# A change to a kernel

A Trainium2 kernel in Tile. Each change is traced through the code before it is run; then its result is given, and at the end why.

## The inputs

From the reference program:

~~~python
kernel_name = 'mk_flamingo_gated_d1_seqx_r4_5f5b74'
~~~

The reference program's inputs, by name, type and shape:

~~~text
x: float32 [4, 512, 512]
ctx_2048: float32 [4, 1024, 512]
g_xattn: float32 [1]
g_ffn: float32 [1]
L0_xattn_Wq: float32 [512, 512]
L0_xattn_bq: float32 [512]
L0_xattn_Wkv: float32 [512, 1024]
L0_xattn_bkv: float32 [1024]
L0_xattn_Wp: float32 [512, 512]
L0_xattn_bp: float32 [512]
L0_ffn_w1: float32 [2048, 512]
L0_ffn_b1: float32 [2048]
L0_ffn_ln_g: float32 [2048]
L0_ffn_ln_b: float32 [2048]
L0_ffn_w2: float32 [512, 2048]
L0_ffn_b2: float32 [512]
~~~

## The kernel

This version passes the check below. Parts that the changes do not touch are left out, as marked.

~~~python
import math
from collections import defaultdict
from contextlib import ExitStack
from functools import partial
import concourse.bass as bass
import concourse.tile as tile
from concourse import mybir
from concourse._compat import with_exitstack
from concourse.masks import make_identity
F32 = mybir.dt.float32
BF16 = mybir.dt.bfloat16
F16 = mybir.dt.float16
I16 = mybir.dt.int16
U8 = mybir.dt.uint8
I32 = mybir.dt.int32
AF = mybir.ActivationFunctionType
ALU = mybir.AluOpType
AX = mybir.AxisListType
PSUM = bass.MemoryType.PSUM
DRAM = bass.MemoryType.DRAM
P = 128
EPS = 1e-5
MAGIC = 12582912.0
LN255 = math.log(255.0)
INT_STEP = 2.0**-24
@with_exitstack
def flamingo_kernel(
    ctx: ExitStack,
    tc: tile.TileContext,
    x: bass.AP,
    cond: bass.AP,
    g_xattn: bass.AP,
    g_ffn: bass.AP,
    wq: bass.AP,
    bq: bass.AP,
    wkv: bass.AP,
    bkv: bass.AP,
    wp: bass.AP,
    bp: bass.AP,
    w1: bass.AP,
    b1: bass.AP,
    ln_g: bass.AP,
    ln_b: bass.AP,
    w2: bass.AP,
    b2: bass.AP,
    out: bass.AP,
):
    nc = tc.nc
    x = x.flatten_outer_dims()
    cond = cond.flatten_outer_dims()
    out = out.flatten_outer_dims()
    NQ, C = x.shape
    NK = cond.shape[0]
    H, HD = 16, 32
    INNER = w1.shape[0]
    QT, KT, CC, IC = NQ // P, NK // P, C // P, INNER // P
    HPG = P // HD
    NG = H // HPG
    QSCALE = 1.0 / math.sqrt(HD)
    def row(v, width):
        return v.rearrange("(a w) -> a w", a=1).broadcast_to([P, width])
    keep = ctx.enter_context(tc.tile_pool(name="keep", bufs=1))
    dram = ctx.enter_context(tc.tile_pool(name="dram", bufs=1, space=DRAM))
    ident = keep.tile([P, P], F32, name="ident")
    make_identity(nc, ident)
    ident_b = keep.tile([P, P], BF16, name="ident_b")
    nc.vector.tensor_copy(ident_b, ident)
    ones = keep.tile([P, P], F32, name="ones")
    nc.vector.memset(ones, 1.0)
    eps = keep.tile([P, 1], F32, name="eps")
    nc.vector.memset(eps, EPS)
    c128 = keep.tile([P, 1], F32, name="c128")
    nc.vector.memset(c128, 128.0)
    ln255 = keep.tile([P, 1], F32, name="ln255")
    nc.vector.memset(ln255, LN255)
    tg1 = keep.tile([P, 1], F32, name="tg1")
    nc.sync.dma_start(tg1, row(g_xattn, 1))
    tg2 = keep.tile([P, 1], F32, name="tg2")
    nc.sync.dma_start(tg2, row(g_ffn, 1))
    nc.scalar.activation(tg1, tg1, AF.Tanh)
    nc.scalar.activation(tg2, tg2, AF.Tanh)
    sq = keep.tile([P, QT, H], F32, name="sq")
    nsq = keep.tile([P, QT, H], F32, name="nsq")
    sv = keep.tile([P, NG], F32, name="sv")
    isv = keep.tile([P, NG], F32, name="isv")
    bv = keep.tile([P, NG], F32, name="bv")
    rowsum = keep.tile([P, QT, H], F32, name="rowsum")
    KB = 512
    q4d = dram.tile([NQ, HPG * C], BF16, name="q4d")
    k4d = dram.tile([NK // HPG, HPG * C], BF16, name="k4d")
    skd = dram.tile([H, NK], F32, name="skd")
    VB = 4
    cTd = [dram.tile([P, CC, VB * P], F32, name=f"cTd{n}") for n in range(KT // VB)]
    vtd = [dram.tile([P, NK], F32, name=f"vtd{g}") for g in range(NG)]
    TG = 4
    ods = [dram.tile([C, TG * P], F32, name=f"od{n}") for n in range(QT // TG)]
    w1q = dram.tile([INNER, C], BF16, name="w1q")
    w2q = dram.tile([C, INNER], F16, name="w2q")
    ws = keep.tile([P, 2], F32, name="ws")
    iws = keep.tile([P, 2], F32, name="iws")
    def rstd_of(pool, var, scale=1.0):
        r = pool.tile([P, 1], F32, tag="rstd", name="rstd")
        nc.scalar.activation(r, var, AF.Sqrt, bias=eps, scale=scale)
        nc.vector.reciprocal(r, r)
        return r
    def stats_of(pool, t, n):
        st = pool.tile([P, n // 512, nc.vector.BN_STATS_DIM], F32, tag=f"st{n}", name="st")
        for i in range(n // 512):
            nc.vector.bn_stats(st[:, i, :], t[:, i * 512 : (i + 1) * 512])
        mv = pool.tile([P, nc.vector.BN_AGGR_DIM], F32, tag="mv", name="mv")
        nc.vector.bn_aggr(mv, st)
        return mv
    def round_to(dst, src):
        nc.vector.tensor_scalar(dst, src, MAGIC, MAGIC, ALU.add, ALU.subtract)
    NR = 9
    wp_sb = keep.tile([P, CC, C], F32, name="wp_sb")
    vecs = {}
    for name in ("bp", "b2"):
        vecs[name] = keep.tile([P, C], F32, name=f"{name}_sb")
    b1r = keep.tile([NR, INNER], BF16, name="b1r")
    def load_for_ffn(pool):
        nc.gpsimd.dma_start(wp_sb, wp.rearrange("(c p) n -> p c n", p=P))
        for name, v, tg in (("bp", bp, tg1), ("b2", b2, tg2)):
            nc.gpsimd.dma_start(vecs[name], row(v, C))
            nc.gpsimd.tensor_scalar(vecs[name], vecs[name], tg, 0.0, ALU.mult, ALU.add)
        bf = pool.tile([1, INNER], F32, tag="wt", name="bf")
        nc.gpsimd.dma_start(bf, b1.rearrange("(a w) -> a w", a=1))
        for n in range(3):
            part = pool.tile([1, INNER], BF16, tag="wi", name="part")
            nc.gpsimd.tensor_copy(part, bf)
            if n < 2:
                nc.gpsimd.tensor_tensor(bf, bf, part, ALU.subtract)
            for a in range(3):
                nc.gpsimd.dma_start(b1r[3 * a + n : 3 * a + n + 1, :], part)
    def key_tile(n):
        a, b = divmod(n, HPG)
        return (a // HPG * HPG + b) * HPG + a % HPG
    at_tile = {key_tile(n): n for n in range(KT)}
    right = partial(tc.tile_pool, side="right")
    flex = ctx.enter_context(right(name="flex", bufs=1))
    vqp = ctx.enter_context(right(name="vq", bufs=2))
    ah = ctx.enter_context(right(name="ah", bufs=2))
    fs = ctx.enter_context(tc.tile_pool(name="fs", bufs=2))
    def view(t, at, shape, dtype):
        n = math.prod(shape) * mybir.dt.size(dtype)
        v = t[:, at : at + n].bitcast(dtype)
        return v.rearrange("p (a b) -> p a b", a=shape[0]) if len(shape) == 2 else v
    KIB = 1024
    fx = flex.tile([P, 21 * KIB], U8, name="fx")
    class Ring:
        def __init__(self, *views):
            self.views, self.n = views, 0
        def next(self):
            self.n += 1
            return self.views[(self.n - 1) % len(self.views)]
    def ring(t, at, shape, dtype, n):
        size = math.prod(shape) * mybir.dt.size(dtype)
        return Ring(*(view(t, at + k * size, shape, dtype) for k in range(n)))
    vqs = {}
    heads = {}
    PIECES = 8
    def load_piece(h, n):
        if h not in heads:
            heads[h] = (
                ah.tile([P, 1, NK // HPG], BF16, name="kT"),
                ah.tile([P, NK], F32, name="skb"),
                ah.tile([P, 1, NQ], BF16, name="qT"),
            )
        kT, skb, qT = heads[h]
        if n in (2, 3):
            a = (n - 2) * NK // 2
            nc.sync.dma_start(
                skb[:, a : a + NK // 2],
                skd[h : h + 1, a : a + NK // 2].broadcast_to([P, NK // 2]),
            )
            return
        dst, src, n = (kT, k4d, n) if n < 2 else (qT, q4d, n - 4)
        a = n * KB
        nc.sync.dma_start_transpose(
            dst[:, :, a : a + KB], src[a : a + KB, h * P : (h + 1) * P]
        )
    def value_scale(g, vmx):
        nc.vector.tensor_reduce(
            sv[:, g : g + 1], vmx, AX.X, ALU.max, apply_absolute_value=True
        )
        nc.vector.tensor_scalar(
            sv[:, g : g + 1], sv[:, g : g + 1], 1.0 / 127.0, 1e-8, ALU.mult, ALU.max
        )
        nc.vector.reciprocal(isv[:, g : g + 1], sv[:, g : g + 1])
    def value_integers(vi, g, vt):
        nc.scalar.activation(vi, vt, AF.Identity, scale=isv[:, g : g + 1])
        return vi
    def values_by_key(vh, g, j, vi):
        nc.gpsimd.tensor_copy(vh, vi)
        if g not in vqs:
            vqs[g] = vqp.tile([P, KT, P], F16, name="vq")
        nc.sync.dma_start_transpose(vqs[g][:, j * VB : (j + 1) * VB, :], vh)
    def projection_step(g):
        nc.gpsimd.tensor_scalar(
            wp_sb[:, g, :], wp_sb[:, g, :], sv[:, g : g + 1], 1.0 / INT_STEP, ALU.mult, ALU.mult
        )
    def integers(pool, f, scale):
        f3 = f.rearrange("p (h d) -> p h d", d=HD)
        amax = pool.tile([P, H], F32, tag="amax", name="amax")
        nc.vector.tensor_reduce(amax, f3, AX.X, ALU.max, apply_absolute_value=True)
        nc.vector.tensor_scalar(scale, amax, 1.0 / 127.0, 1e-8, ALU.mult, ALU.max)
        inv = pool.tile([P, H], F32, tag="inv", name="inv")
        nc.vector.reciprocal(inv, scale)
        nc.vector.tensor_tensor(f3, f3, inv.unsqueeze(2).to_broadcast([P, H, HD]), ALU.mult)
    def transposed(t, psum, tT):
        pt = psum.tile([P, CC, P], F32, tag="tr", name="tr")
        for c in range(CC):
            nc.tensor.transpose(pt[:, c, :], t[:, c * P : (c + 1) * P], ident)
        nc.scalar.copy(tT, pt)
        return tT
    def values_weight(g):
        return wkv[:, C + g * P : C + (g + 1) * P].rearrange("(c p) n -> p c n", p=P)
    def heads3(ap):
        return ap.rearrange("p (h d) -> p h d", d=HD)
    with tc.tile_pool(name="pw", bufs=1) as pw, tc.tile_pool(
        name="pp", bufs=2
    ) as pp, tc.tile_pool(name="pl", bufs=3) as pl, tc.tile_pool(
        name="wr", bufs=2
    ) as wr, tc.tile_pool(name="ps", bufs=2, space=PSUM) as ps:
        WP = C // P
        wabs = pw.tile([P, 2, 2 * WP], F32, name="wabs")
        def weight_piece(n, i, mats):
            v = mats[n].rearrange("(a p) c -> p a c", p=P)
            k = v.shape[1] // WP
            return v[:, i * k : (i + 1) * k, :], k
        def piece_sum(j):
            n, i = divmod(j, WP)
            src, k = weight_piece(n, i, (w1, w2))
            wt = wr.tile([P, INNER], F32, name="wt")
            nc.scalar.dma_start(wt.rearrange("p (a c) -> p a c", a=k), src)
            for half in range(2):
                w_h = wt[:, half * INNER // 2 : (half + 1) * INNER // 2]
                at = 2 * i + half
                nc.scalar.activation(w_h, w_h, AF.Abs, accum_out=wabs[:, n, at : at + 1])
        def weight_scales():
            part = pw.tile([P, 2], F32, name="part")
            nc.vector.tensor_reduce(part, wabs, AX.X, ALU.add)
            tot = ps.tile([P, 2], F32, tag="mm", name="tot")
            nc.tensor.matmul(tot, ones, part, start=True, stop=True)
            nc.vector.tensor_scalar(ws, tot, 1.0 / (C * INNER), 1e-5, ALU.mult, ALU.max)
            nc.vector.reciprocal(iws, ws)
        def piece_ternary(j):
            n, i = divmod(j, WP)
            src, k = weight_piece(n, i, (w1, w2))
            dst, _ = weight_piece(n, i, (w1q, w2q))
            wt = wr.tile([P, INNER], F32, name="wt")
            nc.scalar.dma_start(wt.rearrange("p (a c) -> p a c", a=k), src)
            nc.gpsimd.tensor_scalar(wt, wt, iws[:, n : n + 1], MAGIC, ALU.mult, ALU.add)
            nc.gpsimd.tensor_scalar(wt, wt, -MAGIC, 1.0, ALU.add, ALU.mult)
            wi = wr.tile([P, INNER], (BF16, F16)[n], tag="wi", name="wi")
            nc.gpsimd.tensor_scalar(wi, wt, 1.0, -1.0, ALU.min, ALU.max)
            nc.scalar.dma_start(dst, wi.rearrange("p (a c) -> p a c", a=k))
        wk_sb = [pw.tile([P, C], F32, name=f"wk{c}_sb") for c in range(CC)]
        wv_sb = pw.tile([P, CC, P], F32, name="wv_sb")
        for c in range(CC):
            nc.scalar.dma_start(wk_sb[c], wkv[c * P : (c + 1) * P, :C])
        nc.scalar.dma_start(wv_sb, values_weight(0))
        bk_sb = pw.tile([P, C], F32, name="bk_sb")
        nc.gpsimd.dma_start(bk_sb, row(bkv[:C], C))
        nc.gpsimd.dma_start(bv, bkv[C:].rearrange("(g p) -> p g", p=P))
        wq_sb = pw.tile([P, CC, C], F32, name="wq_sb")
        nc.gpsimd.dma_start(wq_sb, wq.rearrange("(c p) n -> p c n", p=P))
        bq_sb = pw.tile([P, C], F32, name="bq_sb")
        nc.gpsimd.dma_start(bq_sb, row(bq, C))
        nc.vector.tensor_scalar(bq_sb, bq_sb, QSCALE, None, ALU.mult)
        def rows_by_group():
            return pp.tile([P, H, HPG, HD], BF16, name="rows4")
        skall = pw.tile([P, H, KT], F32, name="skall")
        vt = view(fx, 0, (KT // VB, VB * P), F32)
        vmx = pw.tile([P, KT // VB], F32, name="vmx")
        for t in range(KT):
            ct = pl.tile([P, C], F32, tag="in", name="ct")
            kt = key_tile(t)
            nc.sync.dma_start(ct, cond[kt * P : (kt + 1) * P, :])
            if t % VB == 0:
                cT = pp.tile([P, CC, VB * P], F32, name="cT")
            at = slice(t % VB * P, (t % VB + 1) * P)
            transposed(ct, ps, cT[:, :, at])
            kacc = ps.tile([P, C], F32, tag="mm", name="kacc")
            for c in range(CC):
                nc.tensor.matmul(
                    kacc, cT[:, c, at], wk_sb[c], start=(c == 0), stop=(c == CC - 1)
                )
            kf = pp.tile([P, C], F32, tag="f", name="kf")
            nc.vector.tensor_tensor(kf, kacc, bk_sb, ALU.add)
            integers(pp, kf, skall[:, :, kt])
            if t % HPG == 0:
                r4 = rows_by_group()
            round_to(r4[:, :, t % HPG, :], heads3(kf))
            if t % HPG == HPG - 1:
                j = t // HPG
                nc.sync.dma_start(
                    k4d[j * P : (j + 1) * P, :], r4.rearrange("p h r d -> p (h r d)")
                )
            if t % VB == VB - 1:
                j = t // VB
                nc.sync.dma_start(cTd[j], cT)
                vacc = ps.tile([P, VB * P], F32, tag="v", name="vacc")
                for c in range(CC):
                    nc.tensor.matmul(
                        vacc, wv_sb[:, c, :], cT[:, c, :], start=(c == 0), stop=(c == CC - 1)
                    )
                nc.scalar.activation(vt[:, j, :], vacc, AF.Identity, bias=bv[:, 0:1])
                nc.vector.tensor_reduce(
                    vmx[:, j : j + 1], vt[:, j, :], AX.X, ALU.max, apply_absolute_value=True
                )
            if 2 <= t < 18 and t % 2 == 0:
                piece_sum((t - 2) // 2)
            if t == 12:
                load_for_ffn(wr)
            if t == 20:
                weight_scales()
            if t >= 22 and t % 3 == 1:
                piece_ternary((t - 22) // 3)
        pt = ps.tile([P, CC, P], F32, tag="tr", name="skp")
        for c in range(CC):
            a = c * HPG
            nc.tensor.transpose(
                pt[:, c, :], skall[:, a : a + HPG, :].rearrange("p h t -> p (h t)"), ident
            )
        skT = pp.tile([P, CC, P], F32, tag="tT", name="skT")
        nc.scalar.copy(skT, pt)
        nc.sync.dma_start(skd.rearrange("(c a) (t n) -> (a t) c n", c=CC, n=P), skT)
        value_scale(0, vmx)
        for t in range(QT):
            xt = pl.tile([P, C], F32, tag="in", name="xt")
            nc.sync.dma_start(xt, x[t * P : (t + 1) * P, :])
            mv = stats_of(pp, xt, C)
            r = rstd_of(pp, mv[:, 1:2])
            xn = pp.tile([P, C], F32, name="xn")
            nc.vector.tensor_scalar(xn, xt, mv[:, 0:1], r, ALU.subtract, ALU.mult)
            xT = transposed(xn, ps, pp.tile([P, CC, P], F32, tag="tT", name="xT"))
            acc = ps.tile([P, C], F32, tag="mm", name="qacc")
            for c in range(CC):
                nc.tensor.matmul(
                    acc, xT[:, c, :], wq_sb[:, c, :], start=(c == 0), stop=(c == CC - 1)
                )
            qf = pp.tile([P, C], F32, tag="f", name="qf")
            nc.vector.scalar_tensor_tensor(qf, acc, QSCALE, bq_sb, ALU.mult, ALU.add)
            integers(pp, qf, sq[:, t, :])
            r4 = rows_by_group()
            round_to(r4[:, :, 0, :], heads3(qf))
            nc.scalar.copy(
                r4[:, :, 1:, :], r4[:, :, 0:1, :].to_broadcast([P, H, HPG - 1, HD])
            )
            nc.sync.dma_start(
                q4d[t * P : (t + 1) * P, :], r4.rearrange("p h r d -> p (h r d)")
            )
            nc.gpsimd.tensor_scalar(nsq[:, t, :], sq[:, t, :], -1.0, 0.0, ALU.mult, ALU.add)
            if t % 2 == 0:
                vi = value_integers(
                    pp.tile([P, VB * P], I16, name="vi"), 0, vt[:, t // 2, :]
                )
                values_by_key(pp.tile([P, VB * P], F16, name="vh"), 0, t // 2, vi)
            if t in (0, 4, 8, 12):
                piece_ternary(4 + t // 4)
            if 1 <= t <= 4:
                load_piece(0, t - 1)
            if t in (6, 10, 14):
                load_piece(0, 4 + (t - 6) // 4)
        load_piece(0, 7)
        projection_step(0)
    CHUNKS = ((0, 1536), (1536, 1536), (3072, 1024))
    late = partial(tc.tile_pool, reuse_waits="tile")
    asb = ctx.enter_context(late(name="as", bufs=2))
    ar = ctx.enter_context(late(name="ar", bufs=3))
    at = ctx.enter_context(late(name="at", bufs=2))
    asc = ctx.enter_context(late(name="asc", bufs=2, space=PSUM))
    aav = ctx.enter_context(late(name="aav", bufs=1, space=PSUM))
    wvs = ring(fx, 0, (CC, P), F32, 2)
    cTs = ring(fx, 4 * KIB, (CC, 256), F32, 2)
    vgs = ring(fx, 12 * KIB, (VB * P,), F32, 2)
    vis = ring(fx, 16 * KIB, (VB * P,), I16, 2)
    vhs = ring(fx, 18 * KIB, (VB * P,), F16, 2)
    PAIR = (H - 2) * QT
    steps = [(h, t) for h in range(H - 2) for t in range(QT)] + [
        (h, tg * TG + a) for tg in range(QT // TG) for h in (H - 2, H - 1) for a in range(TG)
    ]
    live = {}
    plan = defaultdict(list)
    VW = 256
    NV = NK // VW
    def plan_group(g, i):
        wv_g = wvs.next()
        vmx = fs.tile([P, KT // VB], F32, name="vmx")
        state = {}
        def load(j):
            cT = cTs.next()
            b, a = divmod(j * VW, VB * P)
            nc.sync.dma_start(cT, cTd[b][:, :, a : a + VW])
            state["cT", j] = cT
        def product(j, c):
            if c == 0:
                state["acc"] = aav.tile([P, 512], F32, name="vacc")[:, :VW]
            nc.tensor.matmul(
                state["acc"], wv_g[:, c, :], state["cT", j][:, c, :],
                start=(c == 0), stop=(c == CC - 1),
            )
        def leave(j):
            b, a = divmod(j * VW, VB * P)
            if a == 0:
                state["v", b] = vgs.next()
            nc.scalar.activation(
                state["v", b][:, a : a + VW],
                state.pop("acc"),
                AF.Identity,
                bias=bv[:, g : g + 1],
            )
            state.pop(("cT", j))
        def store(b):
            v = state.pop(("v", b))
            nc.vector.tensor_reduce(
                vmx[:, b : b + 1], v, AX.X, ALU.max, apply_absolute_value=True
            )
            nc.sync.dma_start(vtd[g][:, b * VB * P : (b + 1) * VB * P], v)
        def fetch(j):
            vt = vgs.next()
            nc.sync.dma_start(vt, vtd[g][:, j * VB * P : (j + 1) * VB * P])
            state["vt", j] = vt
        def integer(j):
            state["vi", j] = value_integers(vis.next(), g, state.pop(("vt", j)))
        def turn(j):
            values_by_key(vhs.next(), g, j, state.pop(("vi", j)))
        nc.sync.dma_start(wv_g, values_weight(g))
        load(0)
        for j in range(NV):
            u = i + 1 + 3 * j
            for c in range(CC):
                plan[u + c // 2, c % 2 * 2].append(partial(product, j, c))
            if j + 1 < NV:
                plan[u, 1].append(partial(load, j + 1))
            plan[u + 1, 2].append(partial(leave, j))
            if (j + 1) * VW % (VB * P) == 0:
                plan[u + 2, 1].append(partial(store, j * VW // (VB * P)))
        u = i + 1 + 3 * NV
        plan[u + 2, 0].append(partial(value_scale, g, vmx))
        plan[u + 2, 2].append(partial(projection_step, g))
        for j in range(KT // VB):
            plan[u + 1 + j, 1].append(partial(fetch, j))
            plan[u + 3 + j, 0].append(partial(integer, j))
            plan[u + 4 + j, 0].append(partial(turn, j))
    def scores(i, n):
        h, t = steps[i]
        kT, skb, qT = heads[h]
        if n == 0:
            live[i] = (
                asb.tile([P, NK], F32, name="s"),
                ar.tile([P, len(CHUNKS)], F32, name="m3"),
            )
        s, m3 = live[i]
        k0, w = CHUNKS[n]
        ps_s = asc.tile([P, CHUNKS[0][1]], F32, name="ps_s")
        for b in range(k0 // KB, (k0 + w) // KB):
            a, r = divmod(b, HPG)
            rows = slice(r * HD, (r + 1) * HD)
            nc.tensor.matmul(
                ps_s[:, b * KB - k0 : (b + 1) * KB - k0],
                qT[rows, 0, t * P : (t + 1) * P],
                kT[rows, 0, a * KB : (a + 1) * KB],
                start=True,
                stop=True,
                tile_position=(r * HD, 0),
            )
        nc.vector.tensor_tensor_reduce(
            s[:, k0 : k0 + w],
            ps_s[:, :w],
            skb[:, k0 : k0 + w],
            1.0,
            m3[:, n - 1 : n] if n else -3.0e38,
            ALU.mult,
            ALU.max,
            m3[:, n : n + 1],
        )
    def exps(i):
        h, t = steps[i]
        s, m3 = live.pop(i)
        nb = ar.tile([P, 1], F32, name="nb")
        nc.scalar.activation(
            nb,
            m3[:, len(CHUNKS) - 1 :],
            AF.Identity,
            bias=ln255,
            scale=nsq[:, t, h : h + 1],
        )
        r = ar.tile([P, NK], U8, name="r")
        nc.scalar.activation(
            r.rearrange("p (n two) -> p two n", two=2),
            s.rearrange("p (two n) -> p two n", two=2),
            AF.Exp,
            bias=nb,
            scale=sq[:, t, h : h + 1],
            accum_out=rowsum[:, t, h : h + 1],
        )
        if t % 2 == 0:
            heads["p", h, t // 2] = at.tile([P, 2, KT // 2, P], I16, name="pT", bufs=5)
        nc.sync.dma_start_transpose(
            heads["p", h, t // 2][:, t % 2, :, :],
            r.bitcast(I16),
        )
        if t % TG == TG - 1:
            plan_values(i, h, t // TG)
    def plan_values(i, h, tg):
        pTs = [heads.pop(("p", h, tg * TG // 2 + u)) for u in range(TG // 2)]
        acc = aav.tile([P, 512], F32, name="acc")[:, :P]
        vq = vqs[h // HPG]
        NW = KT // 2 // 4
        spreads = {}
        def spread(k, u, cast=nc.gpsimd.tensor_copy):
            if u == 0:
                spreads[k] = at.tile([P, TG, 2 * NW, P], F16, name="rT")
# ... lines 516 to 538 left out
        def leave():
            o = ar.tile([P, P], F32, name="o", bufs=2)
            nc.scalar.copy(o, acc)
            nc.scalar.dma_start(
                ods[tg][h * HD : (h + 1) * HD, :].rearrange("d (c q) -> c d q", c=TG), o
            )
# ... lines 545 to 549 left out
    GT = 2
    NGT = QT // GT
    dq1 = keep.tile([P, QT], F32, name="dq1")
    w1T = view(fx, 0, (CC, INNER), BF16)
    xis = ring(fx, 16 * KIB, (GT, C + P), BF16, 2).views
    less = keep.tile([1, P], F16, name="less")
    ones_h = keep.tile([P, 1], F16, name="ones_h")
    X, W2 = {}, []
    fm = {}
    def put_x(g, t, at):
        for k in range(GT):
            X[g * GT + k] = view(t, at + 4 * C * k, (C,), F32)
    def bytes_of(t):
        v = t if len(t.shape) == 2 else t.rearrange("p a b -> p (a b)")
        return v.bitcast(U8)
    def take_head():
        return [
            bytes_of(ah.tile([P, *shape], dtype, name=name))
            for name, shape, dtype in (
                ("kT", (1, NK // HPG), BF16), ("skb", (NK,), F32), ("qT", (1, NQ), BF16)
            )
        ]
    def take_values():
        v = bytes_of(vqp.tile([P, KT, P], F16, name="vq"))
        put_x(0, v, 0)
        fm["o"] = ring(v, 4 * KIB, (NG, P), F32, 2)
        fm["step_w"] = ring(fx, 16 * KIB + 2 * GT * (C + P), (H, HD), F32, 1)
    def take_first_head():
        a, b, c = take_head()
        fm["junk"] = a
        put_x(1, b, 0)
        fm["xn"] = view(b, 4 * KIB, (GT, C), F32)
        fm["xqT"] = ring(b, 8 * KIB, (CC + 1, GT * P), BF16, 2)
        fm["wsum"] = view(b, 13 * KIB, (C,), F16)[:1, :]
        fm["wide"] = view(b, 14 * KIB, (H, HD), F32)
        fm["o"] = Ring(*ring(c, 0, (NG, P), F32, 2).views, *fm["o"].views)
    def take_second_head():
        a, b, c = take_head()
        fm["step_w"] = Ring(fm["wide"], view(a, 0, (H, HD), F32))
        vecs["lg"] = view(b, 0, (INNER,), F32)
        vecs["lb"] = view(b, 8 * KIB, (INNER,), F32)
        put_x(2, c, 0)
        ps_a, ps_b = (asc.tile([P, 1536], F32, name="ps_s") for _ in range(2))
        fm["ph"] = Ring(*(p[:, :1024].rearrange("p (n w) -> p n w", n=2) for p in (ps_a, ps_b)))
        fm["tr"], fm["py"] = ps_a[:, 1024:], ps_b[:, 1024:]
    def take_scores():
        ss = [bytes_of(asb.tile([P, NK], F32, name="s")) for _ in range(2)]
        fm["hs"] = [view(s, 8 * KIB * k, (INNER,), F32) for s in ss for k in range(2)]
        fm["h"] = Ring(*fm["hs"])
    def take_rest():
        pTs = [bytes_of_4(at.tile([P, 2, KT // 2, P], I16, name="pT", bufs=5)) for _ in range(5)]
        rTs = [bytes_of_4(at.tile([P, TG, KT // 4, P], F16, name="rT")) for _ in range(2)]
        rs = [ar.tile([P, NK], U8, name="r") for _ in range(3)]
        vq = bytes_of(vqp.tile([P, KT, P], F16, name="vq"))
# ... lines 604 to 615 left out
        fm["py2"] = Ring(*(aav.tile([P, 512], F32, name=name) for name in ("acc", "vacc")))
    def bytes_of_4(t):
        return t.rearrange("p a b c -> p (a b c)").bitcast(U8)
    def small(name, w=GT, bufs=2):
        return fs.tile([P, w], F32, name=name, bufs=bufs)
    def newton(v):
        n = v.shape[1]
        y = small(f"y{n}", n)
        nc.vector.tensor_scalar(
            y.bitcast(I32), v.bitcast(I32), -0.5, float(0x5F3759DF), ALU.mult, ALU.add
        )
        u = small(f"yu{n}", n)
        for _ in range(3):
            nc.vector.scalar_tensor_tensor(u, y, -0.5, y, ALU.mult, ALU.mult)
            nc.vector.tensor_tensor(u, u, v, ALU.mult)
            nc.vector.scalar_tensor_tensor(y, u, 1.5, y, ALU.add, ALU.mult)
        return [y[:, k * GT : (k + 1) * GT] for k in range(n // GT)]
# ... lines 633 to 655 left out
    def factors_q(gq):
        v = small("vq_")
        nc.vector.tensor_scalar(
            v, ff.pop(("ss", gq)), 1.0 / INNER, EPS, ALU.mult, ALU.add
        )
        (r,) = newton(v)
        dq2 = small("dq2", bufs=3)
        ff["sc", gq] = quant_scales("h", ff.pop(("ah", gq)), r, 1, dq2)
        nc.vector.tensor_scalar(dq2, dq2, tg2, 1.0 / INT_STEP, ALU.mult, ALU.mult)
        ff["dq2", gq] = dq2
    def has(g):
        return 0 <= g < NGT
    def quant_scales(tag, a, r2, w, dq):
        nc.vector.tensor_tensor(a, a, r2, ALU.mult)
        nc.vector.tensor_scalar(a, a, 1e-5, None, ALU.max)
        sc = small(f"sc{tag}")
        nc.vector.reciprocal(sc, a)
        nc.vector.scalar_tensor_tensor(sc, sc, 127.0, r2, ALU.mult, ALU.mult)
        nc.vector.tensor_scalar(dq, a, 1.0 / 127.0, ws[:, w : w + 1], ALU.mult, ALU.mult)
        return sc
    ff = {}
    def tiles(g):
        return range(g * GT, (g + 1) * GT)
    def load_x(t):
        nc.sync.dma_start(X[t], x[t * P : (t + 1) * P, :])
    def load_o(t):
        o = fm["o"].next()
        tg, a = divmod(t, TG)
        nc.sync.dma_start(
            o, ods[tg][:, a * P : (a + 1) * P].rearrange("(g p) n -> p g n", p=P)
        )
        ff["o", t] = o
    def bias_x(t):
        nc.gpsimd.tensor_tensor(X[t], X[t], vecs["bp"], ALU.add)
    def steps_x(g):
        step = fs.tile([P, GT, H], F32, name="step")
        nc.vector.reciprocal(step, rowsum[:, g * GT : (g + 1) * GT, :])
        for i, t in enumerate(tiles(g)):
            ff["step", t] = step[:, i, :]
    def wide_step(t):
        step_w = fm["step_w"].next()
        step = ff.pop(("step", t))
        nc.scalar.copy(step_w, step.unsqueeze(2).to_broadcast([P, H, HD]))
        ff["step_w", t] = step_w
    def bias_y(g):
        for t in tiles(g):
            nc.gpsimd.tensor_tensor(X[t], X[t], vecs["b2"], ALU.add)
    def turned_steps(t, pst=None):
        if ("step_w", t) not in ff:
            wide_step(t)
# ... lines 706 to 714 left out
    def scale_o(t):
        o = ff["o", t]
        nc.vector.tensor_tensor(o, ff.pop(("pst", t)), o, ALU.mult)
    def project(t):
        o = ff.pop(("o", t))
        ff["py", t] = fm["py"]
        for k in range(NG):
            nc.tensor.matmul(
                fm["py"], o[:, k, :], wp_sb[:, k, :], start=(k == 0), stop=(k == NG - 1)
            )
    def residual_x(t):
        py = ff.pop(("py", t))
        nc.vector.scalar_tensor_tensor(X[t], py, tg1, X[t], ALU.mult, ALU.add)
        st = fs.tile([P, nc.vector.BN_STATS_DIM], F32, name="st")
        nc.vector.bn_stats(st, X[t])
        if t % GT == 0:
            ff["mv", t // GT] = fs.tile([P, GT, nc.vector.BN_AGGR_DIM], F32, name="mv")
        nc.vector.bn_aggr(ff["mv", t // GT][:, t % GT, :], st)
    def integers_x(g):
        mv = ff.pop(("mv", g))
        r, r2 = ff.pop(("rx", g))
        xn = fm["xn"]
# ... lines 737 to 742 left out
        nc.vector.tensor_reduce(a, xn, AX.X, ALU.max, apply_absolute_value=True)
# ... lines 744 to 759 left out
    def turned_x(t):
        g, i = divmod(t, GT)
        pt = fm["tr"].bitcast(BF16)
        pt = pt[:, : (CC + 1) * P].rearrange("p (c n) -> p c n", c=CC + 1)
        for c in range(CC + 1):
            nc.tensor.transpose(pt[:, c, :], xis[g % 2][:, i, c * P : (c + 1) * P], ident_b)
        ff["ptx", t] = pt
    def turned_x_out(t):
        g, i = divmod(t, GT)
        if i == 0:
            ff["xqT", g] = fm["xqT"].next()
        nc.scalar.copy(ff["xqT", g][:, :, i * P : (i + 1) * P], ff.pop(("ptx", t)))
# ... lines 772 to 794 left out
    def gelu(g):
        sg = small("sg")
        for i, t in enumerate(tiles(g)):
            nc.scalar.activation(
                ff["h", t], ff["h", t], AF.Gelu, accum_out=sg[:, i : i + 1]
            )
        nm = small("nm")
        nc.scalar.activation(nm, sg, AF.Copy, scale=-1.0 / INNER)
        ff["nm", g] = nm
    def squares(t, acc, bias=0.0):
        nc.scalar.activation(fm["junk"], ff["h", t], AF.Square, bias=bias, accum_out=acc)
    def variance(g):
        sv_ = small("sv_")
        for i, t in enumerate(tiles(g)):
            squares(t, sv_[:, i : i + 1], ff["nm", g][:, i : i + 1])
        ff["var", g] = sv_
# ... lines 811 to 822 left out
    def norm_squares(t):
        g, i = divmod(t, GT)
        squares(t, ff["ss", g][:, i : i + 1])
    def integers_h(t):
        g, i = divmod(t, GT)
        hi = fm["hi"].next()
        nc.scalar.activation(
            hi, ff.pop(("h", t)), AF.Identity, bias=c128, scale=ff["sc", g][:, i : i + 1]
        )
        hT = fm["hT"].next()
        nc.sync.dma_start_transpose(hT, hi.bitcast(F16))
        ff["hT", t] = hT
    def result(t):
        g, i = divmod(t, GT)
        hT = ff.pop(("hT", t))
        py = fm["py2"].next()
        for k in range(IC):
            nc.tensor.matmul(
                py, hT[:, k, :], W2[k // 8][:, k % 8, :], start=(k == 0), stop=False
            )
        nc.tensor.matmul(py, less, fm["wsum"], start=False, stop=True)
        ff["py2", t] = py
    def residual_y(t):
        g, i = divmod(t, GT)
        py = ff.pop(("py2", t))
        nc.vector.scalar_tensor_tensor(
            X[t], py, ff["dq2", g][:, i : i + 1], X[t], ALU.mult, ALU.add
        )
        nc.sync.dma_start(out[t * P : (t + 1) * P, :], X[t])
    def weight_sums():
        pw2 = fm["py2"].next()[:1, :]
        for k in range(IC):
            nc.tensor.matmul(
                pw2, ones_h, W2[k // 8][:, k % 8, :], start=(k == 0), stop=(k == IC - 1)
            )
        nc.vector.tensor_copy(fm["wsum"], pw2)
    def turn(s):
        gx, gi, gn, gy = s + 2, s + 1, s - 1, s - 2
        def run(f, g, *i):
            if has(g):
                f(*(g * GT + k for k in i) if i else (g,))
# ... lines 864 to 868 left out
        for n2 in range(2):
            run(lambda t: hidden(t, n2), s, 0)
            if n2 == 0:
                run(norm_squares, gn, 0)
# ... lines 873 to 875 left out
        for n2 in range(2):
            run(lambda t: hidden(t, n2), s, 1)
            if n2 == 0:
                run(normal, gn, 1)
# ... lines 880 to 909 left out
    def at_unit(i, n, *fs_):
        plan[i, n].extend(fs_)
    def first_steps(t):
        turned_steps(t, aav.tile([P, 512], F32, name="vacc"))
    def first_project(t, n):
        half, k = divmod(n, NG)
        if n == 0:
            ff["py", t] = aav.tile([P, 512], F32, name="vacc")
        cols = slice(half * C // 2, (half + 1) * C // 2)
        nc.tensor.matmul(
            ff["py", t][:, cols], ff["o", t][:, k, :], wp_sb[:, k, cols],
            start=(k == 0), stop=(k == NG - 1),
        )
    for j in range(8):
        a = j * INNER // 8
        at_unit(
            190 + 3 * j, 1,
            partial(
                nc.sync.dma_start_transpose,
                w1T[:, :, a : a + INNER // 8],
                w1q[a : a + INNER // 8, :],
            ),
        )
    at_unit(201, 0, take_values)
    at_unit(201, 1, partial(nc.gpsimd.memset, xis[0][:, :, C:], 0.0))
    for t in range(2):
        at_unit(240, t, partial(load_x, t))
# ... lines 937 to 955 left out
    with tc.manual_schedule():
        nc.vector.memset(less, -128.0 * INT_STEP)
        nc.vector.memset(ones_h, 1.0)
        for i in range(len(steps)):
            h, t = steps[i]
            for n in range(len(CHUNKS)):
                scores(i, n)
                if n == 0 and t == 0 and h % HPG == 0 and h // HPG + 1 < NG:
                    plan_group(h // HPG + 1, i)
                if n == 0 and i:
                    exps(i - 1)
                for run in plan.pop((i, n), ()):
                    run()
            if h + 2 < H and t % 2 == 0:
                load_piece(h + 1, t // 2)
            if 0 <= i - PAIR < TG:
                for n in ((0, 4), (2, 1), (3, 5), (6, 7))[i - PAIR]:
                    load_piece(H - 1, n)
        last = len(steps)
        def rest(i, n):
            return plan.pop((i, n), [])
        def run(fs_):
            for f in fs_:
                f()
        exps(last - 1)
        casts = []
        for i in range(last, last + 8):
            for f in rest(i, 2):
                if isinstance(f, partial) and i < last + 4:
                    casts.append(partial(f, cast=nc.scalar.copy))
                else:
                    casts.append(f)
        casts = iter(casts)
        def cast(n):
            for _ in range(n):
                next(casts, lambda: None)()
        take_second_head()
        take_scores()
        nc.gpsimd.memset(xis[1][:, :, C:], 0.0)
        for t in tiles(2):
            load_x(t)
# ... lines 997 to 1013 left out
        for name, v in (("lg", ln_g), ("lb", ln_b)):
            nc.sync.dma_start(vecs[name], row(v, INNER))
        steps_x(2)
        hidden(0, 0)
# ... lines 1018 to 1065 left out
_INS = [
# ... lines 1067 to 1070 left out
_OUTS = [((4, 512, 512), "float32")]
def kernel(**inputs):
# ... lines 1073 to 1079 left out
    for name in _INS:
        a = _np.ascontiguousarray(inputs[name])
        arrays[f"in_{name}_dram"] = a
        args.append(nc.dram_tensor(f"in_{name}_dram", a.shape, _mybir.dt.from_np(a.dtype), kind="ExternalInput").ap())
    for i, (shape, dtype) in enumerate(_OUTS):
        dt = _mybir.dt.from_np(_np.dtype(dtype))
        args.append(nc.dram_tensor(f"out_{i}_dram", shape, dt, kind="ExternalOutput").ap())
# ... lines 1087 to 1092 left out
~~~

## The check

Each version is built for the chip and then run in the instruction-level simulator with its race detector on. The run must end, and the outputs must be finite and agree with the reference within bounds. A version can fail by a data race, a semaphore race, a deadlock, NaN or inf, wrong values, a read of memory that it has not written, or a refusal by the build. The simulator fills memory that was never written with NaN and refuses most reads of bytes that still belong to an earlier tile. Tile gives a tile its slot at its first write; tiles of one tag take their slots in the order in which the code first writes them, while other ready work may be reordered; a deadlock over slots is found when the kernel is built.

## Change 1, to the kernel above

~~~diff
--- before.py
+++ after.py
@@ -119,12 +119,15 @@
         vecs[name] = keep.tile([P, C], F32, name=f"{name}_sb")
     b1r = keep.tile([NR, INNER], BF16, name="b1r")
     def load_for_ffn(pool):
-        nc.gpsimd.dma_start(wp_sb, wp.rearrange("(c p) n -> p c n", p=P))
+        nc.sync.dma_start(wp_sb, wp.rearrange("(c p) n -> p c n", p=P))
         for name, v, tg in (("bp", bp, tg1), ("b2", b2, tg2)):
-            nc.gpsimd.dma_start(vecs[name], row(v, C))
+            nc.sync.dma_start(vecs[name], row(v, C))
+        bf = pool.tile([1, INNER], F32, tag="wt", name="bf")
+        nc.sync.dma_start(bf, b1.rearrange("(a w) -> a w", a=1))
+        return bf
+    def vectors_for_ffn(bf, pool):
+        for name, tg in (("bp", tg1), ("b2", tg2)):
             nc.gpsimd.tensor_scalar(vecs[name], vecs[name], tg, 0.0, ALU.mult, ALU.add)
-        bf = pool.tile([1, INNER], F32, tag="wt", name="bf")
-        nc.gpsimd.dma_start(bf, b1.rearrange("(a w) -> a w", a=1))
         for n in range(3):
             part = pool.tile([1, INNER], BF16, tag="wi", name="part")
             nc.gpsimd.tensor_copy(part, bf)
@@ -224,15 +227,20 @@
     ) as wr, tc.tile_pool(name="ps", bufs=2, space=PSUM) as ps:
         WP = C // P
         wabs = pw.tile([P, 2, 2 * WP], F32, name="wabs")
+        pieces = []
         def weight_piece(n, i, mats):
             v = mats[n].rearrange("(a p) c -> p a c", p=P)
             k = v.shape[1] // WP
             return v[:, i * k : (i + 1) * k, :], k
-        def piece_sum(j):
+        def piece_load(j):
             n, i = divmod(j, WP)
             src, k = weight_piece(n, i, (w1, w2))
             wt = wr.tile([P, INNER], F32, name="wt")
-            nc.scalar.dma_start(wt.rearrange("p (a c) -> p a c", a=k), src)
+            nc.sync.dma_start(wt.rearrange("p (a c) -> p a c", a=k), src)
+            pieces.append(wt)
+        def piece_sum(j):
+            n, i = divmod(j, WP)
+            wt = pieces.pop(0)
             for half in range(2):
                 w_h = wt[:, half * INNER // 2 : (half + 1) * INNER // 2]
                 at = 2 * i + half
@@ -246,125 +254,183 @@
             nc.vector.reciprocal(iws, ws)
         def piece_ternary(j):
             n, i = divmod(j, WP)
-            src, k = weight_piece(n, i, (w1, w2))
-            dst, _ = weight_piece(n, i, (w1q, w2q))
-            wt = wr.tile([P, INNER], F32, name="wt")
-            nc.scalar.dma_start(wt.rearrange("p (a c) -> p a c", a=k), src)
-            nc.gpsimd.tensor_scalar(wt, wt, iws[:, n : n + 1], MAGIC, ALU.mult, ALU.add)
-            nc.gpsimd.tensor_scalar(wt, wt, -MAGIC, 1.0, ALU.add, ALU.mult)
+            wt = pieces.pop(0)
+            nc.scalar.activation(wt.bitcast(I32), wt, AF.Identity, scale=iws[:, n : n + 1])
             wi = wr.tile([P, INNER], (BF16, F16)[n], tag="wi", name="wi")
-            nc.gpsimd.tensor_scalar(wi, wt, 1.0, -1.0, ALU.min, ALU.max)
-            nc.scalar.dma_start(dst, wi.rearrange("p (a c) -> p a c", a=k))
+            nc.gpsimd.tensor_scalar(wi, wt.bitcast(I32), 1.0, -1.0, ALU.min, ALU.max)
+            pieces.append(wi)
+        def piece_store(j):
+            n, i = divmod(j, WP)
+            dst, k = weight_piece(n, i, (w1q, w2q))
+            nc.sync.dma_start(dst, pieces.pop(0).rearrange("p (a c) -> p a c", a=k))
         wk_sb = [pw.tile([P, C], F32, name=f"wk{c}_sb") for c in range(CC)]
         wv_sb = pw.tile([P, CC, P], F32, name="wv_sb")
-        for c in range(CC):
-            nc.scalar.dma_start(wk_sb[c], wkv[c * P : (c + 1) * P, :C])
-        nc.scalar.dma_start(wv_sb, values_weight(0))
+        wq_sb = pw.tile([P, CC, C], F32, name="wq_sb")
         bk_sb = pw.tile([P, C], F32, name="bk_sb")
-        nc.gpsimd.dma_start(bk_sb, row(bkv[:C], C))
-        nc.gpsimd.dma_start(bv, bkv[C:].rearrange("(g p) -> p g", p=P))
-        wq_sb = pw.tile([P, CC, C], F32, name="wq_sb")
-        nc.gpsimd.dma_start(wq_sb, wq.rearrange("(c p) n -> p c n", p=P))
         bq_sb = pw.tile([P, C], F32, name="bq_sb")
-        nc.gpsimd.dma_start(bq_sb, row(bq, C))
-        nc.vector.tensor_scalar(bq_sb, bq_sb, QSCALE, None, ALU.mult)
-        def rows_by_group():
-            return pp.tile([P, H, HPG, HD], BF16, name="rows4")
         skall = pw.tile([P, H, KT], F32, name="skall")
         vt = view(fx, 0, (KT // VB, VB * P), F32)
         vmx = pw.tile([P, KT // VB], F32, name="vmx")
-        for t in range(KT):
-            ct = pl.tile([P, C], F32, tag="in", name="ct")
-            kt = key_tile(t)
-            nc.sync.dma_start(ct, cond[kt * P : (kt + 1) * P, :])
-            if t % VB == 0:
-                cT = pp.tile([P, CC, VB * P], F32, name="cT")
-            at = slice(t % VB * P, (t % VB + 1) * P)
-            transposed(ct, ps, cT[:, :, at])
-            kacc = ps.tile([P, C], F32, tag="mm", name="kacc")
+        LEAD, END = 8, 4
+        order = [("k", t) for t in range(LEAD)]
+        for t in range(QT - END):
+            a = LEAD + 2 * t
+            order += [("q", t), ("k", a), ("k", a + 1)]
+        order += [("q", t) for t in range(QT - END, QT)]
+        assert len(order) == KT + QT
+        rows_in, turned = {}, {}
+        rows4 = {}
+        def load_rows(i):
+            kind, t = order[i]
+            rows_in[i] = pl.tile([P, C], F32, tag="in", name="in")
+            src, n = (cond, key_tile(t)) if kind == "k" else (x, t)
+            nc.sync.dma_start(rows_in[i], src[n * P : (n + 1) * P, :])
+        def normalise(i):
+            xt = rows_in[i]
+            mv = stats_of(pp, xt, C)
+            r = rstd_of(pp, mv[:, 1:2])
+            nc.vector.tensor_scalar(xt, xt, mv[:, 0:1], r, ALU.subtract, ALU.mult)
+        def turn_rows(i):
+            kind, t = order[i]
+            if kind == "q":
+                tT = pp.tile([P, CC, P], F32, tag="tT", name="xT")
+            else:
+                if t % VB == 0:
+                    rows4["cT"] = pp.tile([P, CC, VB * P], F32, name="cT")
+                tT = rows4["cT"][:, :, t % VB * P : (t % VB + 1) * P]
+            turned[i] = transposed(rows_in.pop(i), ps, tT)
+        def project_rows(i):
+            kind, t = order[i]
+            tT = turned.pop(i)
+            acc = ps.tile([P, C], F32, tag="mm", name=f"{kind}acc")
             for c in range(CC):
                 nc.tensor.matmul(
-                    kacc, cT[:, c, at], wk_sb[c], start=(c == 0), stop=(c == CC - 1)
+                    acc,
+                    tT[:, c, :],
+                    wk_sb[c] if kind == "k" else wq_sb[:, c, :],
+                    start=(c == 0),
+                    stop=(c == CC - 1),
                 )
-            kf = pp.tile([P, C], F32, tag="f", name="kf")
-            nc.vector.tensor_tensor(kf, kacc, bk_sb, ALU.add)
-            integers(pp, kf, skall[:, :, kt])
-            if t % HPG == 0:
-                r4 = rows_by_group()
-            round_to(r4[:, :, t % HPG, :], heads3(kf))
-            if t % HPG == HPG - 1:
-                j = t // HPG
-                nc.sync.dma_start(
-                    k4d[j * P : (j + 1) * P, :], r4.rearrange("p h r d -> p (h r d)")
-                )
-            if t % VB == VB - 1:
-                j = t // VB
-                nc.sync.dma_start(cTd[j], cT)
+            if kind == "k" and t % VB == VB - 1:
                 vacc = ps.tile([P, VB * P], F32, tag="v", name="vacc")
                 for c in range(CC):
                     nc.tensor.matmul(
-                        vacc, wv_sb[:, c, :], cT[:, c, :], start=(c == 0), stop=(c == CC - 1)
+                        vacc, wv_sb[:, c, :], rows4["cT"][:, c, :],
+                        start=(c == 0), stop=(c == CC - 1),
                     )
-                nc.scalar.activation(vt[:, j, :], vacc, AF.Identity, bias=bv[:, 0:1])
-                nc.vector.tensor_reduce(
-                    vmx[:, j : j + 1], vt[:, j, :], AX.X, ALU.max, apply_absolute_value=True
+                nc.scalar.activation(vt[:, t // VB, :], vacc, AF.Identity, bias=bv[:, 0:1])
+            return acc
+        def quantise_rows(i, acc):
+            kind, t = order[i]
+            f = pp.tile([P, C], F32, tag="f", name="f")
+            if kind == "k":
+                nc.vector.tensor_tensor(f, acc, bk_sb, ALU.add)
+                integers(pp, f, skall[:, :, key_tile(t)])
+                if t % HPG == 0:
+                    rows4["k"] = pp.tile([P, H, HPG, HD], BF16, name="rows4k")
+                round_to(rows4["k"][:, :, t % HPG, :], heads3(f))
+                if t % VB == VB - 1:
+                    nc.vector.tensor_reduce(
+                        vmx[:, t // VB : t // VB + 1], vt[:, t // VB, :], AX.X, ALU.max,
+                        apply_absolute_value=True,
+                    )
+            else:
+                nc.vector.scalar_tensor_tensor(f, acc, QSCALE, bq_sb, ALU.mult, ALU.add)
+                integers(pp, f, sq[:, t, :])
+                r4 = rows4["q", t] = pp.tile([P, H, HPG, HD], BF16, name="rows4q")
+                round_to(r4[:, :, 0, :], heads3(f))
+                nc.gpsimd.tensor_scalar(nsq[:, t, :], sq[:, t, :], -1.0, 0.0, ALU.mult, ALU.add)
+        def spread_rows(i):
+            kind, t = order[i]
+            if kind == "q":
+                r4 = rows4["q", t]
+                nc.scalar.copy(
+                    r4[:, :, 1:, :], r4[:, :, 0:1, :].to_broadcast([P, H, HPG - 1, HD])
                 )
-            if 2 <= t < 18 and t % 2 == 0:
-                piece_sum((t - 2) // 2)
-            if t == 12:
-                load_for_ffn(wr)
-            if t == 20:
-                weight_scales()
-            if t >= 22 and t % 3 == 1:
-                piece_ternary((t - 22) // 3)
-        pt = ps.tile([P, CC, P], F32, tag="tr", name="skp")
-        for c in range(CC):
-            a = c * HPG
-            nc.tensor.transpose(
-                pt[:, c, :], skall[:, a : a + HPG, :].rearrange("p h t -> p (h t)"), ident
-            )
-        skT = pp.tile([P, CC, P], F32, tag="tT", name="skT")
-        nc.scalar.copy(skT, pt)
-        nc.sync.dma_start(skd.rearrange("(c a) (t n) -> (a t) c n", c=CC, n=P), skT)
-        value_scale(0, vmx)
-        for t in range(QT):
-            xt = pl.tile([P, C], F32, tag="in", name="xt")
-            nc.sync.dma_start(xt, x[t * P : (t + 1) * P, :])
-            mv = stats_of(pp, xt, C)
-            r = rstd_of(pp, mv[:, 1:2])
-            xn = pp.tile([P, C], F32, name="xn")
-            nc.vector.tensor_scalar(xn, xt, mv[:, 0:1], r, ALU.subtract, ALU.mult)
-            xT = transposed(xn, ps, pp.tile([P, CC, P], F32, tag="tT", name="xT"))
-            acc = ps.tile([P, C], F32, tag="mm", name="qacc")
+        def store_rows(i):
+            kind, t = order[i]
+            if kind == "q":
+                nc.sync.dma_start(
+                    q4d[t * P : (t + 1) * P, :],
+                    rows4.pop(("q", t)).rearrange("p h r d -> p (h r d)"),
+                )
+            elif t % HPG == HPG - 1:
+                j = t // HPG
+                nc.sync.dma_start(
+                    k4d[j * P : (j + 1) * P, :],
+                    rows4["k"].rearrange("p h r d -> p (h r d)"),
+                )
+        def store_turned(i):
+            kind, t = order[i]
+            if kind == "k" and t % VB == VB - 1:
+                nc.sync.dma_start(cTd[t // VB], rows4["cT"])
+        def key_scales():
+            pt = ps.tile([P, CC, P], F32, tag="tr", name="skp")
             for c in range(CC):
-                nc.tensor.matmul(
-                    acc, xT[:, c, :], wq_sb[:, c, :], start=(c == 0), stop=(c == CC - 1)
+                a = c * HPG
+                nc.tensor.transpose(
+                    pt[:, c, :], skall[:, a : a + HPG, :].rearrange("p h t -> p (h t)"), ident
                 )
-            qf = pp.tile([P, C], F32, tag="f", name="qf")
-            nc.vector.scalar_tensor_tensor(qf, acc, QSCALE, bq_sb, ALU.mult, ALU.add)
-            integers(pp, qf, sq[:, t, :])
-            r4 = rows_by_group()
-            round_to(r4[:, :, 0, :], heads3(qf))
-            nc.scalar.copy(
-                r4[:, :, 1:, :], r4[:, :, 0:1, :].to_broadcast([P, H, HPG - 1, HD])
-            )
-            nc.sync.dma_start(
-                q4d[t * P : (t + 1) * P, :], r4.rearrange("p h r d -> p (h r d)")
-            )
-            nc.gpsimd.tensor_scalar(nsq[:, t, :], sq[:, t, :], -1.0, 0.0, ALU.mult, ALU.add)
-            if t % 2 == 0:
-                vi = value_integers(
-                    pp.tile([P, VB * P], I16, name="vi"), 0, vt[:, t // 2, :]
-                )
-                values_by_key(pp.tile([P, VB * P], F16, name="vh"), 0, t // 2, vi)
-            if t in (0, 4, 8, 12):
-                piece_ternary(4 + t // 4)
-            if 1 <= t <= 4:
-                load_piece(0, t - 1)
-            if t in (6, 10, 14):
-                load_piece(0, 4 + (t - 6) // 4)
-        load_piece(0, 7)
-        projection_step(0)
+            skT = pp.tile([P, CC, P], F32, tag="tT", name="skT")
+            nc.scalar.copy(skT, pt)
+            nc.sync.dma_start(skd.rearrange("(c a) (t n) -> (a t) c n", c=CC, n=P), skT)
+            value_scale(0, vmx)
+        extra = defaultdict(list)
+        extra[0] += [partial(nc.sync.dma_start, wv_sb, values_weight(0))]
+        extra[1] += [
+            partial(nc.sync.dma_start, bk_sb, row(bkv[:C], C)),
+            partial(nc.sync.dma_start, bv, bkv[C:].rearrange("(g p) -> p g", p=P)),
+        ]
+        extra[3] += [
+            partial(nc.sync.dma_start, wq_sb, wq.rearrange("(c p) n -> p c n", p=P)),
+            partial(nc.sync.dma_start, bq_sb, row(bq, C)),
+        ]
+        extra[4] += [partial(nc.vector.tensor_scalar, bq_sb, bq_sb, QSCALE, None, ALU.mult)]
+        for j in range(8):
+            extra[6 + 2 * j].append(partial(piece_load, j))
+            extra[8 + 2 * j].append(partial(piece_sum, j))
+            extra[24 + 2 * j + j // 2].append(partial(piece_load, j))
+            extra[26 + 2 * j + j // 2].append(partial(piece_ternary, j))
+            extra[28 + 2 * j + j // 2].insert(0, partial(piece_store, j))
+        extra[23] += [weight_scales]
+        def ffn_load():
+            pieces.append(load_for_ffn(wr))
+        extra[22].append(ffn_load)
+        extra[23].append(lambda: vectors_for_ffn(pieces.pop(0), wr))
+        LASTK = KT + QT - END - 1
+        for n in range(4):
+            extra[LASTK + 1 + n].append(partial(load_piece, 0, n))
+        with tc.manual_schedule():
+            load_rows(0)
+            for c in range(CC):
+                nc.scalar.dma_start(wk_sb[c], wkv[c * P : (c + 1) * P, :C])
+            for i in range(1, 4):
+                load_rows(i)
+            turn_rows(0)
+            n = len(order)
+            for i in range(n + 2):
+                if i + 4 < n:
+                    load_rows(i + 4)
+                if i + 1 < n:
+                    turn_rows(i + 1)
+                if 0 <= i - 1 < n:
+                    spread_rows(i - 1)
+                if i + 2 < n and order[i + 2][0] == "q":
+                    normalise(i + 2)
+                if i < n:
+                    acc = project_rows(i)
+                    store_turned(i)
+                    quantise_rows(i, acc)
+                if i == LASTK + 1:
+                    key_scales()
+                if 0 <= i - 2 < n:
+                    store_rows(i - 2)
+                for f in extra.pop(i, ()):
+                    f()
+            assert not extra
+            for m in range(4):
+                load_piece(0, 4 + m)
+            projection_step(0)
     CHUNKS = ((0, 1536), (1536, 1536), (3072, 1024))
     late = partial(tc.tile_pool, reuse_waits="tile")
     asb = ctx.enter_context(late(name="as", bufs=2))
@@ -383,6 +449,14 @@
     ]
     live = {}
     plan = defaultdict(list)
+    first = {}
+    def first_integer(j):
+        first[j] = value_integers(vis.next(), 0, vt[:, j, :])
+    def first_turn(j):
+        values_by_key(vhs.next(), 0, j, first.pop(j))
+    for j in range(KT // VB):
+        plan[j // 2, 1 + j % 2].append(partial(first_integer, j))
+        plan[1 + j // 2, j % 2].append(partial(first_turn, j))
     VW = 256
     NV = NK // VW
     def plan_group(g, i):
@@ -960,7 +1034,7 @@
             h, t = steps[i]
             for n in range(len(CHUNKS)):
                 scores(i, n)
-                if n == 0 and t == 0 and h % HPG == 0 and h // HPG + 1 < NG:
+                if n == 0 and t == (5 if h == 0 else 0) and h % HPG == 0 and h // HPG + 1 < NG:
                     plan_group(h // HPG + 1, i)
                 if n == 0 and i:
                     exps(i - 1)
~~~

### Trace

1. Hunks in order.
 a. `load_for_ffn` moves its loads to `nc.sync` and returns `bf`. `vectors_for_ffn(bf, pool)` does the arithmetic. Tags `wt` and `wi` of `wr`; tiles `wp_sb`, `vecs`, `b1r`.
 b. `piece_load`, `piece_sum`, `piece_ternary` and `piece_store` pass tiles through the list `pieces`. Rounding becomes an Identity activation into `wt.bitcast(I32)`.
 c. Loads of `wv_sb`, `bk_sb`, `bv`, `wq_sb` and `bq_sb` move into the dict `extra`.
 d. The key and query loops become one pipeline over `order` inside `tc.manual_schedule()`. Tags `in`, `tT`, `cT`, `mm`, `tr`, `v`, `f`, `rows4k`, `rows4q`; `xn`, `vi` and `vh` leave `pp`.
 e. `first_integer` and `first_turn` move group 0's value integers into `plan`, using `vis` and `vhs` in `fx`.
 f. `plan_group(1, ...)` starts at t == 5 instead of 0.

2. The FIFO `pieces`. Sums: load j at 6+2j, sum j at 8+2j. `extra[8]` is [sum 0, load 1], and `extra[22]` is [sum 7, ffn_load], so the list then holds only `bf`. Trip 23 runs `weight_scales`, then pops `bf`. Ternary loads fall at 24, 26, 29, 31, 34, 36, 39, 41; ternaries two later; stores four later. At 26: ternary 0 pops wt0 and appends wi0, then load 1 gives [wi0, wt1]. At 28 store 0, inserted first, pops wi0 and ternary 1 pops wt1. At 31: ternary 2, then load 3, gives [wi2, wt3]. At 43: store 6, ternary 7; at 45: store 7. Every pop takes its own tile, and no more than two `wt` are live.

3. New operands of the ternary. ScalarE writes int32 in SBUF over the same 4-byte elements it reads, one for one. GpSimd then reads int32 and clips to [-1, 1], all in SBUF. `value_integers` already uses an Identity activation to an integer dtype for its rounding. No PSUM operand reaches GpSimd here.

4. Length and last trips. KT = 32 and QT = 16, so n = 48. `order` holds 8 + 12*3 + 4 = 48 entries. k31 is at 8 + 3*11 + 2 = 43 = LASTK. Trip 44 runs `key_scales` after `quantise_rows(43)`. `store_rows(43)` runs at trip 45 before `extra[45]`, which holds `load_piece(0, 1)`, reader of k4d rows 512 to 1023. `load_piece(0, 2)` at 46 follows the `skd` store. Queries store their last row at trip 49, before pieces 4 to 7. These reads follow their writers.

5. `fx`. `vt` is 8 * 2 KiB = bytes 0 to 16 KiB; `vis` is 16 to 18 KiB and `vhs` 18 to 20 KiB. `first_integer(7)` runs at plan[3, 2] and is the last read of `vt`; `plan_group(1, 5)` overwrites byte 0 onward at step 5. Ordered. Group 1: u = 5+1+48 = 54, last turn at 54+4+7 = 65. Head 4 starts at step 64, and its first `plan_values` comes in `exps(67)`, run at step 68. Closed by those indices. For group 0, `exps(3)` runs at step 4 and `vqs[0]` exists from `plan[1, 0]`. The placement of the products lies in the omitted part of `plan_values`, so nothing is claimed there.

6. Space in `pp`. A `rows4` tile is 16*4*32*2 = 4 KiB. One tag of two becomes two tags of two: +8 KiB. `xn` (2 * 2 KiB), `vi` (2 * 1 KiB) and `vh` (2 * 1 KiB) leave: -8 KiB. The change is zero. PSUM: `tr`, `mm` and `v` at two banks each, 6 of 8.

7. Who writes each weight and bias before its first read?
 - `wk_sb[c]`: DMAs issued before `turn_rows(0)`; first read in `project_rows(0)`. Written.
 - `wv_sb`: `extra[0]`, first read at t = 3. Written.
 - `bv`: `extra[1]`, first read in the activation at t = 3. Written.
 - `wq_sb`, `bq_sb`: `extra[3]`, `bq_sb` scaled in `extra[4]`; first query is index 8. Written.
 - `bk_sb`: its only load is `partial(nc.sync.dma_start, bk_sb, row(bkv[:C], C))` in `extra[1]`.

8. `bk_sb` followed by hand. Trip i = 0: `load_rows(4)`, `turn_rows(1)`, `acc = project_rows(0)`, `store_turned(0)`, `quantise_rows(0, acc)`. order[0] is ("k", 0), so this emits `nc.vector.tensor_tensor(f, acc, bk_sb, ALU.add)`. Only afterwards does `for f in extra.pop(i, ())` run, and `extra[0]` holds just the `wv_sb` load. Trip i = 1 emits the same add for key tile 1, and then `extra[1]` emits the first write of `bk_sb`. Could Tile turn the pair around? It derives dependencies from the traced order: the read comes first, so the later DMA is a write after a read and must follow both adds. The removed code issued `nc.gpsimd.dma_start(bk_sb, ...)` ahead of the loop; that line is gone and nothing replaces it before trip 1. Two adds, over [128, 512] F32, read a tile that nobody has written and that has had no first write to give it a slot.

9. Slots of `in`. `pl` still has `bufs=3`, while `load_rows(0)` to `load_rows(3)` come before `turn_rows(0)`. At trip i, rows i+1 to i+4 are live when `load_rows(i + 4)` is emitted. Is this a circular wait? With each engine keeping its own order, the sync DMA for row 3 waits for the PE transposes of row 0, and those need only row 0, `ident` and a `tr` bank. No engine cycle exists that way. If the manual order were one global order for slots, the fourth load could not be placed before the release. `rows4q` has the same shape at trip 46: `quantise_rows(46)` comes before `store_rows(44)`. The printed lines do not settle which rule holds, so a slot deadlock remains possible, not certain.

10. Weighing. The `bk_sb` read before its only write is certain on every schedule and is met in the first trip, while tracing or at the first key add. NaN in `f` would be its consequence, reached later than the refused read. The slot question in step 9 is second and depends on the builder. The forecast is a failure by a read of memory never written.

Verdict before the run: it reads memory that it has not written, or goes out of bounds (chance of passing: 3 in 100).

### Result

The version read memory that it had not written, or went out of bounds.

~~~text
RuntimeError: Attempt to read data for sbuf tensor bk_sb_149 (id: 34) accessed memory that's uninitialized
~~~

## Trying a fix

Step 8 found this fault: the message's `bk_sb_149` (id: 34) is the tile `bk_sb`, read by trips 0 and 1 before `extra[1]` loads it. The load must precede trip 0. Every later entry of `extra` reaches its readers in time.

~~~diff
--- before.py
+++ after.py
@@ -379,5 +379,4 @@
         extra[0] += [partial(nc.sync.dma_start, wv_sb, values_weight(0))]
         extra[1] += [
-            partial(nc.sync.dma_start, bk_sb, row(bkv[:C], C)),
             partial(nc.sync.dma_start, bv, bkv[C:].rearrange("(g p) -> p g", p=P)),
         ]
@@ -403,4 +402,5 @@
         with tc.manual_schedule():
             load_rows(0)
+            nc.sync.dma_start(bk_sb, row(bkv[:C], C))
             for c in range(CC):
                 nc.scalar.dma_start(wk_sb[c], wkv[c * P : (c + 1) * P, :C])
~~~

The single load of `bk_sb` now precedes both early adds in traced order, so Tile makes them wait for it. It needs no busy slot and adds no space. It stands ahead of the fourth `in` tile, so it cannot join a wait over the three slots. The run seems to have passed the build, which weakens the deadlock worry. Left are faults in later phases, such as the moved group 0 integers or the omitted product placement. Chance of passing: 79 in 100.

The patched version read memory that it had not written, or went out of bounds.

~~~text
RuntimeError: Attempt to read data for sbuf tensor cT_246 (id: 57) accessed memory that's partially uninitialized
~~~

### A second try, on top of the first

The first fault is gone: the message no longer names `bk_sb`, and another fault that it hid now shows, on `cT_246` (id: 57). Trip i emits `turn_rows(i + 1)` before `project_rows(i)`. At trip 3, index 4 is ("k", 4), and 4 % VB == 0 puts a new tile in `rows4["cT"]`, with one quarter written. `project_rows(3)` and `store_turned(3)` then read that tile whole instead of key tiles 0 to 3. Part d's shared entry set this off. `rows4["k"]` has the same slip: `quantise_rows(4)` replaces it at trip 4, `store_rows(3)` reads it at trip 5; index 7 is stored at trip 9, after `quantise_rows(9)` replaced it for key tile 8. A repair must give each group's readers that group's tile. Keys holding the group number do so without changing the order.

~~~diff
--- before.py
+++ after.py
@@ -297,6 +297,6 @@
             else:
                 if t % VB == 0:
-                    rows4["cT"] = pp.tile([P, CC, VB * P], F32, name="cT")
-                tT = rows4["cT"][:, :, t % VB * P : (t % VB + 1) * P]
+                    rows4["cT", t // VB] = pp.tile([P, CC, VB * P], F32, name="cT")
+                tT = rows4["cT", t // VB][:, :, t % VB * P : (t % VB + 1) * P]
             turned[i] = transposed(rows_in.pop(i), ps, tT)
         def project_rows(i):
@@ -316,5 +316,5 @@
                 for c in range(CC):
                     nc.tensor.matmul(
-                        vacc, wv_sb[:, c, :], rows4["cT"][:, c, :],
+                        vacc, wv_sb[:, c, :], rows4["cT", t // VB][:, c, :],
                         start=(c == 0), stop=(c == CC - 1),
                     )
@@ -328,6 +328,6 @@
                 integers(pp, f, skall[:, :, key_tile(t)])
                 if t % HPG == 0:
-                    rows4["k"] = pp.tile([P, H, HPG, HD], BF16, name="rows4k")
-                round_to(rows4["k"][:, :, t % HPG, :], heads3(f))
+                    rows4["k", t // HPG] = pp.tile([P, H, HPG, HD], BF16, name="rows4k")
+                round_to(rows4["k", t // HPG][:, :, t % HPG, :], heads3(f))
                 if t % VB == VB - 1:
                     nc.vector.tensor_reduce(
@@ -359,10 +359,10 @@
                 nc.sync.dma_start(
                     k4d[j * P : (j + 1) * P, :],
-                    rows4["k"].rearrange("p h r d -> p (h r d)"),
+                    rows4["k", j].rearrange("p h r d -> p (h r d)"),
                 )
         def store_turned(i):
             kind, t = order[i]
             if kind == "k" and t % VB == VB - 1:
-                nc.sync.dma_start(cTd[t // VB], rows4["cT"])
+                nc.sync.dma_start(cTd[t // VB], rows4["cT", t // VB])
         def key_scales():
             pt = ps.tile([P, CC, P], F32, tag="tr", name="skp")
~~~

Every read of `cT` and `rows4k` now names its own group, and all four quarters are written first. The space is unchanged. Two slots suffice: the third `cT` comes at trip 8, after the first is read at trip 3, and the third `rows4k` at trip 9, after the store at trip 5. Longer tile lives could still upset slot placement, and faults in the moved group 0 values may remain hidden, but no printed line shows one. Chance of passing: 82 in 100.

The patched version passed the check.

The run confirms both patches together (the patched version was not run on a chip): each reader gets written data of its own group. This cures the faults, adds no order beyond what the data need, and keeps the pipeline. No run tested the `rows4["k"]` hunks alone. The first try's "Left are faults in later phases" was false: the next fault was in this same pipeline, at trip 3.

## Why change 1 failed

Two rules decide the case. The first comes from the code and the check: dependencies follow the written order, so a later load cannot supply an earlier read, and an add that reads unwritten bytes is refused. The old kernel was protected by `nc.gpsimd.dma_start(bk_sb, row(bkv[:C], C))` ahead of its key loop.

The second is Python's: a dict entry is looked up when the line that reads it is traced, so a stage that rebinds it first hands every delayed reader the new tile. In the old loop, the projection, the products and both stores of a group came before the next group's `cT` or `r4` was made.

A chip would be harmed too (not run). It would add whatever SBUF held to the keys of order[0] and order[1], which are `cond` tiles 0 and 4 by `key_tile`. With that mended, the rebound entries would still send wrong rows to `cTd[0]` and `k4d`.

The trace in hindsight. Step 8 decided the first failure. The slot doubts of step 9 are settled by the runs: a deadlock over slots is found when the kernel is built, and the versions were built and got as far as a read of data; the patched version then ran to the end.

The trace missed the rebinding of `rows4["cT"]` and `rows4["k"]`. Step 4 tried only key 31, which no later key follows, so a delayed reader there still meets its own tile. The second run showed the `cT` fault; no run shows the `rows4["k"]` fault alone. Step 5 left the placement of the products open, as its lines are left out; the patched version passed with it as it is.

To carry over. When loads move into per-trip lists of a software pipeline, check for each tile whether the list runs before or after that trip's reader, from trip 0. Where a stage runs a trip ahead, or a reader runs one or more trips behind, also check that a shared name still means the old tile at each delayed use.
